# A change to a kernel

A Trainium2 kernel in raw Bass. Each change is traced through the code before it is run; then its result is given, and at the end why.

## The inputs

The reference program's inputs, by name, type and shape:

~~~text
x: float32 [128, 64, 128]
ctx_512: float32 [128, 64, 64]
fside_BxSxS_0: float32 [128, 64, 64]
L0_xattn_a_ln1_g: float32 [128]
L0_xattn_a_ln1_b: float32 [128]
L0_xattn_a_ln2_g: float32 [64]
L0_xattn_a_ln2_b: float32 [64]
L0_xattn_a_Wq: float32 [128, 128]
L0_xattn_a_bq: float32 [128]
L0_xattn_a_Wk: float32 [64, 128]
L0_xattn_a_bk: float32 [128]
L0_xattn_a_Wv: float32 [64, 128]
L0_xattn_a_bv: float32 [128]
L0_xattn_a_Wo: float32 [128, 128]
L0_xattn_a_bo: float32 [128]
L0_xattn_v_ln1_g: float32 [128]
L0_xattn_v_ln1_b: float32 [128]
L0_xattn_v_ln2_g: float32 [64]
L0_xattn_v_ln2_b: float32 [64]
L0_xattn_v_Wq: float32 [128, 128]
L0_xattn_v_bq: float32 [128]
L0_xattn_v_Wk: float32 [64, 128]
L0_xattn_v_bk: float32 [128]
L0_xattn_v_Wv: float32 [64, 128]
L0_xattn_v_bv: float32 [128]
L0_xattn_v_Wo: float32 [128, 128]
L0_xattn_v_bo: float32 [128]
L0_xattn_ln_g: float32 [128]
L0_xattn_ln_b: float32 [128]
L0_xattn_fc_W: float32 [128, 128]
L0_xattn_fc_b: float32 [128]
L1_xattn_Wq: float32 [128, 128]
L1_xattn_bq: float32 [128]
L1_xattn_Wk: float32 [64, 128]
L1_xattn_bk: float32 [128]
L1_xattn_Wv: float32 [64, 128]
L1_xattn_bv: float32 [128]
L1_xattn_Wo: float32 [128, 128]
L1_xattn_bo: float32 [128]
~~~

## The kernel

This version passes the check below. Parts that the changes do not touch are left out, as marked.

~~~python
import numpy as np
from contextlib import ExitStack
import concourse.bass as bass
from concourse import mybir
F32 = mybir.dt.float32
ACT = mybir.ActivationFunctionType
ALU = mybir.AluOpType
AX = mybir.AxisListType
BATCH, S, D, C, E = 128, 64, 128, 64, 128
P = 128
PAIRS = 4
GROUPS = BATCH // (2 * PAIRS)
DUOS = PAIRS // 2
SCALE = float(E) ** -0.5
EPS = 1e-5
EARLY = 2
AHEAD = 4
X_SLOTS, CT_SLOTS, OUT_SLOTS = GROUPS, 5, 3
CFN_SLOTS, RES_SLOTS, X1T_SLOTS, RSTD_SLOTS, Z_SLOTS, SLOTS = 4, 4, 4, 4, 3, 2
VAR1_ON_POOL = range(4, 13)
COLS128 = ["a_ln1_g", "a_ln1_b", "v_ln1_g", "v_ln1_b", "ln_g", "ln_b",
           "a_bq", "a_bk", "a_bv", "v_bq", "v_bk", "v_bv", "1_bq", "1_bk", "1_bv", "1_bo", "fc_b"]
COLS64 = ["a_ln2_g", "a_ln2_b", "v_ln2_g", "v_ln2_b"]
ROWS = ["a_bo", "v_bo"]
W_SCORE = ["a_Wq", "v_Wq"]
W128 = ["a_Wo", "v_Wo", "fc_W", "1_Wq", "1_WqT", "1_Wo"]
W64 = ["a_Wk", "a_Wv", "v_Wk", "v_Wv"]
WT = ["1_WkT", "1_WvT", "1_WvT"]
def landed(g, slots):
    return 16 * (g // slots + 1)
def need(eng, sem, value):
    if value > 0:
        eng.wait_ge(sem, min(value, GROUPS))
def attention_kernel(nc, x, cf, ct, w_score, w64, w128, wt, cols128, cols64, rows, out):
    with ExitStack() as ctx:
        def sb(name, shape):
            return ctx.enter_context(nc.sbuf_tensor(name, shape, F32))
        def sem(name):
            return ctx.enter_context(nc.semaphore(name))
        w_score_sb = sb("w_score_sb", [P, len(W_SCORE), 128])
        w64_sb = sb("w64_sb", [C, len(W64), 128])
        w128_sb = sb("w128_sb", [P, len(W128), 128])
        wt_sb = sb("wt_sb", [E, len(WT), C])
        cols128_sb = sb("cols128_sb", [P, len(COLS128)])
        cols64_sb = sb("cols64_sb", [C, len(COLS64)])
        rows_sb = sb("rows_sb", [1, len(ROWS), 128])
        ident = sb("ident", [P, P])
        centre128 = sb("centre128", [P, P])
        centre64 = sb("centre64", [C, C])
        ones = sb("ones", [P, P])
        part64 = sb("part64", [1, C])
        cols128_d = sb("cols128_d", [P, len(COLS128)])
        cols128_c = sb("cols128_c", [P, len(COLS128)])
        cols64_c = sb("cols64_c", [C, len(COLS64)])
        affine = {s: sb(f"affine_{s}", [P, P]) for s in ("a1", "v1", "ln")}
        affine.update({s: sb(f"affine_{s}", [C, C]) for s in ("a2", "v2")})
        wqT = {s: sb(f"wqT_{s}", [E, D]) for s in "av"}
        wkT = {s: sb(f"wkT_{s}", [E, C]) for s in "av"}
        wvT = {s: sb(f"wvT_{s}", [E, C]) for s in "av"}
        wk1T = sb("wk1T", [E, C + 1])
        fc_bias = sb("fc_bias", [D, 1])
        out1_bias = sb("out1_bias", [D, 1])
        row_bias = sb("row_bias", [D, 1])
        bq1 = sb("bq1", [E, 1])
        m0 = sb("m0", [D, 2 * C])
        w0 = sb("w0", [2 * C, D])
        w_fc = sb("w_fc", [D, D])
        m1 = sb("m1", [D, C + 1])
# ... lines 69 to 74 left out
        cf_sb = sb("cf_sb", [P, GROUPS, PAIRS, 2, C])
        ct_sb = sb("ct_sb", [C + 1, CT_SLOTS, DUOS, 2, 2, S])
        stats0 = sb("stats0", [P, GROUPS, 3 * PAIRS, 6])
        e_sum = sb("e_sum", [P, EARLY, 3 * PAIRS, 2])
# ... lines 79 to 131 left out
        def bank(name, shape):
            return ctx.enter_context(nc.psum_tensor(name, shape, F32))
        ps_z = bank("ps_z", [P, 512])
        ps_s = bank("ps_s", [P, 2, 512])
        ps_r = bank("ps_r", [P, 512])
        ps_d = bank("ps_d", [P, 512])
        ps_p = bank("ps_p", [P, 512])
        ps_g = bank("ps_g", [P, 2, 512])
        cols_in = sem("cols_in")
        first_weights_in = sem("first_weights_in")
        late_weights_in = sem("late_weights_in")
        x_in = [sem(f"x_in{g}") for g in range(GROUPS)]
        cf_in = [sem(f"cf_in{g}") for g in range(GROUPS)]
        ct_in = [sem(f"ct_in{s}") for s in range(CT_SLOTS)]
        out_stored = [sem(f"out_stored{s}") for s in range(OUT_SLOTS)]
        ct_ones_made = sem("ct_ones_made")
        zeros_made = sem("zeros_made")
        constants_made = sem("constants_made")
        scaled_made = sem("scaled_made")
        affines_made = sem("affines_made")
        folds_made = sem("folds_made")
# ... lines 153 to 173 left out
        e_sums_done, e_parts_done, e_x_var_done, e_cf_var_done = (
            sem(s) for s in ("e_sums_done", "e_parts_done", "e_x_var_done", "e_cf_var_done"))
        e_x_rstd_done, e_x_sr_done, e_x_shift_done = (
            sem(s) for s in ("e_x_rstd_done", "e_x_sr_done", "e_x_shift_done"))
# ... lines 178 to 183 left out
        LATE_LOADS = 3
        FOLDS = ["wqT_a", "wkT_a", "wqT_v", "wkT_v", "m0_a", "m0_v",
                 "wvT_a", "wvT_v", "fc_bias", "out1_bias", "w_fc", "m1", "w0_a", "w0_v", "w1", "bq1", "t1_bias"]
        LATE_FOLDS = ["wvT_a", "wvT_v", "fc_bias", "out1_bias", "row_bias", "w_fc", "m1", "w0_a", "w0_v", "w1",
                      "bq1", "t1_bias"]
        def upto(name):
            return FOLDS.index(name) + 1
        def upto_late(name):
            return LATE_FOLDS.index(name) + 1
        FOLD_PS = {"wqT_a": ps_r[:, 0:P], "wkT_a": ps_d[:, 0:P], "wqT_v": ps_p[:, 0:P], "wkT_v": ps_g[:, 0, 0:P],
# ... lines 194 to 198 left out
        def fold_ps(name):
            return FOLD_PS[name]
        def w(name):
            if name in W_SCORE:
                return w_score_sb[:, W_SCORE.index(name), :]
            return w128_sb[:, W128.index(name), :]
        def wc(name):
            return w64_sb[:, W64.index(name), :]
        def col(tile, name, names=COLS128):
            return tile[:, names.index(name):names.index(name) + 1]
        def row(name):
            return rows_sb[0:1, ROWS.index(name), :]
        def by_pair(ps):
            return ps.rearrange("p (a s) -> p a s", a=PAIRS)
        def by_batch(ps):
            return ps.rearrange("p (a b s) -> p a b s", a=PAIRS, b=2)
        LOW, HIGH = slice(0, C), slice(C, 2 * C)
        HALF = (LOW, HIGH)
        TILES = ((0, 0), (1, 1), (1, 0), (0, 1))
        XCOLS, CCOLS = slice(0, PAIRS), slice(PAIRS, 3 * PAIRS)
        def cfT_bank():
            return ps_s[:, 0, :]
        block = ctx.enter_context(nc.Block())
        @block.sync
        def _(sp):
            def load_x(g):
                sp.dma_start(x_sb[:, g, :, :], x[g, :, :, :]).then_inc(x_in[g], 16)
            def load_cf(g):
                sp.dma_start(cf_sb[:, g, :, :, :], cf[g, :, :, :, :]).then_inc(cf_in[g], 16)
            def load_ct(g):
                if g == 0:
                    sp.wait_ge(ct_ones_made, 1)
                need(sp, s1_made, g - CT_SLOTS + 1)
                sp.dma_start(ct_sb[0:C, g % CT_SLOTS, :, :, :, :], ct[g, :, :, :, :, :]
                             ).then_inc(ct_in[g % CT_SLOTS], 16)
            def store(g):
                sp.wait_ge(final_done, g + 1)
                sp.dma_start(out[g, :, :], out_sb[:, g % OUT_SLOTS, :]).then_inc(out_stored[g % OUT_SLOTS], 16)
            load_x(0)
            load_cf(0)
            load_x(1)
            load_cf(1)
            sp.dma_start(w128_sb[:, :, :], w128).then_inc(late_weights_in, 16)
            sp.dma_start(wt_sb[:, :, :], wt).then_inc(late_weights_in, 16)
            sp.dma_start(rows_sb[:, :, :], rows).then_inc(late_weights_in, 16)
            for g in range(2, GROUPS):
                if g >= AHEAD:
                    sp.wait_ge(cf_in[g - AHEAD], 16)
                load_x(g)
                load_cf(g)
                if g - 2 < CT_SLOTS:
                    load_ct(g - 2)
            for g in range(GROUPS):
                if CT_SLOTS + g < GROUPS:
                    load_ct(CT_SLOTS + g)
                store(g)
            for slot in range(OUT_SLOTS):
                sp.wait_ge(out_stored[slot], 16 * ((GROUPS - 1 - slot) // OUT_SLOTS + 1))
        @block.gpsimd
        def _(pool):
            pool.memset(ident[:, :], 0.0).then_inc(zeros_made, 1)
            pool.memset(ones[:, :], 1.0)
            pool.memset(part64[:, :], 1.0 / C)
            pool.memset(inv_n[:, 0:PAIRS], 1.0 / D)
            pool.memset(inv_n[:, PAIRS:3 * PAIRS], 1.0 / C)
            pool.memset(minus_half[:, :], -0.5)
            pool.wait_ge(zeros_made, 1)
            pool.affine_select(out=ident[:, :], in_=ident[:, :], compare_op=ALU.not_equal, fill=1.0,
                               base=0, pattern=[[-1, P]], channel_multiplier=1).then_inc(constants_made, 1)
            pool.wait_ge(constants_made, 1)
            def early_rstd_x(g):
                pool.wait_ge(e_x_var_done, g + 1)
                pool.tensor_tensor(rstd0[:, g, XCOLS], e_var[:, g, XCOLS], minus_half[:, XCOLS],
                                   ALU.pow).then_inc(e_x_rstd_done, 1)
            def early_shift_x(g):
                pool.wait_ge(e_x_rstd_done, g + 1)
                pool.tensor_tensor(e_sr[:, g, XCOLS], e_sum[:, g, XCOLS, 0], rstd0[:, g, XCOLS],
                                   ALU.mult).then_inc(e_x_sr_done, 1)
                pool.wait_ge(e_x_sr_done, g + 1)
                pool.tensor_scalar(shift0[:, g, XCOLS], e_sr[:, g, XCOLS], -0.5, 1.0, ALU.mult,
                                   ALU.add).then_inc(e_x_shift_done, 1)
            def early_rstd_cf(g):
                pool.wait_ge(e_cf_var_done, g + 1)
                pool.tensor_tensor(rstd0[:, g, CCOLS], e_var[:, g, CCOLS], minus_half[:, CCOLS],
                                   ALU.pow).then_inc(e_cf_rstd_done, 1)
            def early_shift_cf(g):
                pool.wait_ge(e_cf_rstd_done, g + 1)
                pool.tensor_tensor(e_sr[:, g, CCOLS], e_sum[:, g, CCOLS, 0], rstd0[:, g, CCOLS],
                                   ALU.mult).then_inc(e_cf_sr_done, 1)
                pool.wait_ge(e_cf_sr_done, g + 1)
                pool.tensor_scalar(shift0[:, g, CCOLS], e_sr[:, g, CCOLS], -0.5, 1.0, ALU.mult,
                                   ALU.add).then_inc(e_cf_shift_done, 1)
# ... lines 291 to 318 left out
            def shifts(g):
                n, slot = g - EARLY + 1, g % RSTD_SLOTS
                pool.wait_ge(rstd0_done, n)
                pool.tensor_tensor(st_sr[:, :], st_sum[:, g % SLOTS, :, 0], rstd0[:, slot, :],
                                   ALU.mult).then_inc(st_sr_done, 1)
                pool.wait_ge(st_sr_done, n)
                pool.tensor_scalar(shift0[:, slot, :], st_sr[:, :], -0.5, 1.0, ALU.mult,
                                   ALU.add).then_inc(shift0_done, 1)
            def of_cf(st, g):
                return (st[:, g % RSTD_SLOTS, CCOLS].rearrange("p (h a) -> p a h", h=2)
                        .unsqueeze(3).broadcast_to([P, PAIRS, 2, C]))
            def scale_cf(g):
                pool.wait_ge(cf_in[g], 16)
                pool.wait_ge(rstd0_done, g - EARLY + 1)
                need(pool, cfn_done, g - EARLY)
                pool.tensor_tensor(cf_scaled[:, :, :, :], cf_sb[:, g, :, :, :], of_cf(rstd0, g),
                                   ALU.mult).then_inc(cf_scaled_done, 1)
            def shift_cf(g):
                n = g - EARLY + 1
                pool.wait_ge(shift0_done, n)
                need(pool, mix0_made, g - CFN_SLOTS + 1)
                pool.wait_ge(cf_scaled_done, n)
                pool.tensor_tensor(cfn_sb[:, g % CFN_SLOTS, :, :, :], cf_scaled[:, :, :, :], of_cf(shift0, g),
                                   ALU.add).then_inc(cfn_done, 1)
# ... lines 343 to 345 left out
                pool.tensor_tensor(p1_m2[:, :], stats1[:, slot, :, 2], stats1[:, slot, :, 5], ALU.add)
                pool.tensor_tensor(p1_diff[:, :], stats1[:, slot, :, 1], stats1[:, slot, :, 4],
                                   ALU.subtract).then_inc(p1_sums_done, 1)
                pool.wait_ge(p1_sums_done, n)
                pool.tensor_tensor(p1_diff2[:, :], p1_diff[:, :], p1_diff[:, :], ALU.mult)
                pool.tensor_scalar(p1_within[:, :], p1_m2[:, :], 1.0 / D, EPS, ALU.mult,
                                   ALU.add).then_inc(p1_parts_done, 1)
                pool.wait_ge(p1_parts_done, n)
                pool.tensor_scalar(p1_between[:, :], p1_diff2[:, :], 0.25, 0.0, ALU.mult,
                                   ALU.add).then_inc(p1_between_done, 1)
                pool.wait_ge(p1_between_done, n)
                pool.tensor_tensor(p1_var[:, :], p1_within[:, :], p1_between[:, :],
                                   ALU.add).then_inc(p1_var_done, 1)
            def rstd_of_res(g):
                slot = g % SLOTS
                need(pool, x1_done, g - SLOTS + 1)
                if g in VAR1_ON_POOL:
                    pool.wait_ge(p1_var_done, VAR1_ON_POOL.index(g) + 1)
                    var = p1_var[:, :]
                else:
                    pool.wait_ge(v1_var_done, g + 1 - (len(VAR1_ON_POOL) if g > VAR1_ON_POOL[-1] else 0))
                    var = v1_var[:, slot, :]
                pool.tensor_tensor(rstd1[:, slot, :], var, minus_half[:, XCOLS], ALU.pow).then_inc(rstd1_done, 1)
            early_rstd_x(0)
            early_shift_x(0)
            early_rstd_cf(0)
            early_shift_cf(0)
            early_rstd_x(1)
            early_shift_x(1)
            early_rstd_cf(1)
            early_shift_cf(1)
            variances(2)
            rstds(2)
            shifts(2)
            scale_cf(2)
            shift_cf(2)
            variances(3)
            variances(4)
            rstds(3)
            shifts(3)
            rstds(4)
            scale_cf(3)
            rstd_of_res(0)
            shift_cf(3)
            shifts(4)
            variances(5)
            rstds(5)
# ... lines 393 to 451 left out
            shifts(14)
            scale_cf(13)
            rstd_of_res(9)
            variances(15)
            shift_cf(13)
            rstds(15)
            shifts(15)
            variance_res(10)
            scale_cf(14)
            rstd_of_res(10)
            shift_cf(14)
            variance_res(11)
            rstd_of_res(11)
            scale_cf(15)
            shift_cf(15)
            variance_res(12)
            rstd_of_res(12)
            rstd_of_res(13)
            rstd_of_res(14)
            rstd_of_res(15)
        @block.scalar
        def _(act):
            act.dma_start(cols128_sb[:, :], cols128).then_inc(cols_in, 16)
            act.dma_start(cols64_sb[:, :], cols64).then_inc(cols_in, 16)
            act.dma_start(w_score_sb[:, :, :], w_score).then_inc(first_weights_in, 16)
            act.dma_start(w64_sb[:, :, :], w64).then_inc(first_weights_in, 16)
            act.wait_ge(constants_made, 1)
            nc.scalar.activation(warm[:, :], ones[0:1, 0:1], ACT.Exp)
            def copy_fold(name, dst, src, scale=1.0, bias=None, done=late_folds_copied):
                act.wait_ge(folds_made, upto(name))
                if bias is None:
                    nc.scalar.mul(dst, src, scale).then_inc(done, 1)
                else:
                    nc.scalar.activation(dst, src, ACT.Identity, bias=bias, scale=scale).then_inc(done, 1)
            def copy_early_folds_1():
                act.wait_ge(scaled_made, 1)
                for s in "av":
                    copy_fold(f"wqT_{s}", wqT[s][:, :], fold_ps(f"wqT_{s}"), 1.0, col(cols128_d, f"{s}_bq"), folds_copied)
                    copy_fold(f"wkT_{s}", wkT[s][:, :], fold_ps(f"wkT_{s}")[:, 0:C], 1.0, col(cols128_c, f"{s}_bk"),
                              folds_copied)
            def copy_early_folds_2():
                copy_fold("m0_a", m0[:, 0:C], fold_ps("m0_a")[:, 0:C], SCALE, None, folds_copied)
                copy_fold("m0_v", m0[:, C:2 * C], fold_ps("m0_v")[:, 0:C], SCALE, None, folds_copied)
            def copy_late_folds_1():
                act.wait_ge(late_weights_in, 16 * LATE_LOADS)
                nc.scalar.copy(wk1T[:, C:C + 1], col(cols128_sb, "1_bk"))
                nc.scalar.copy(wk1T[:, 0:C], wt_sb[:, 0, :])
                copy_fold("wvT_a", wvT["a"][:, :], fold_ps("wvT_a")[:, 0:C], 1.0, col(cols128_c, "a_bv"))
                copy_fold("wvT_v", wvT["v"][:, :], fold_ps("wvT_v")[:, 0:C], 1.0, col(cols128_c, "v_bv"))
                copy_fold("fc_bias", fc_bias[:, :], fold_ps("fc_bias")[:, 0:1], 1.0, col(cols128_sb, "fc_b"))
                copy_fold("out1_bias", out1_bias[:, :], fold_ps("out1_bias")[:, 0:1], 1.0, col(cols128_sb, "1_bo"))
                act.wait_ge(late_folds_copied, upto_late("out1_bias"))
                nc.scalar.activation(row_bias[:, :], fc_bias[:, :], ACT.Identity, bias=out1_bias[:, :], scale=1.0
                                     ).then_inc(late_folds_copied, 1)
                copy_fold("w_fc", w_fc[:, :], fold_ps("w_fc"))
            def copy_late_folds_2():
                copy_fold("m1", m1[:, :], fold_ps("m1")[:, 0:C + 1], SCALE)
                copy_fold("w0_a", w0[0:C, :], fold_ps("w0_a")[0:C, :])
                copy_fold("w0_v", w0[C:2 * C, :], fold_ps("w0_v")[C:2 * C, :])
                copy_fold("w1", w1[:, :], fold_ps("w1"))
            def copy_bq1():
                copy_fold("bq1", bq1[:, :], fold_ps("bq1")[:, 0:1], -1.0, col(cols128_sb, "1_bq"))
            def copy_t1_bias():
                copy_fold("t1_bias", t1_bias[:, :], fold_ps("t1_bias")[0:C + 1, 0:1], SCALE)
            def z(g):
                slot = g % RSTD_SLOTS
                act.wait_ge(x_in[g], 16)
                if g < EARLY:
                    act.wait_ge(e_x_shift_done, g + 1)
                else:
                    act.wait_ge(shift0_done, g - EARLY + 1)
                need(act, zT_made, g - Z_SLOTS + 1)
                for p in range(PAIRS):
                    last = nc.scalar.activation(z_sb[:, g % Z_SLOTS, p, :], x_sb[:, g, p, :], ACT.Identity,
                                                bias=shift0[:, slot, p:p + 1], scale=rstd0[:, slot, p:p + 1])
                last.then_inc(z_done, 1)
            def copy_zT(g):
                act.wait_ge(zT_made, g + 1)
                need(act, t0_made, g - SLOTS + 1)
                nc.scalar.copy(zT_sb[:, g % SLOTS, :], ps_z[:, :]).then_inc(zT_copied, 1)
            def copy_cfT(g):
                act.wait_ge(cfT_made, g + 1)
                need(act, s0_made, g - SLOTS + 1)
                nc.scalar.copy(cfT_sb[:, g % SLOTS, :, :, :, :], cfT_bank().rearrange("p (u b v s) -> p u b v s", u=DUOS, b=2, v=2)
                               ).then_inc(cfT_copied, 1)
            def copy_t0(g):
                act.wait_ge(t0_made, g + 1)
                need(act, s0_made, g - SLOTS + 1)
                nc.scalar.copy(t0_sb[:, g % SLOTS, :, :, :], by_batch(ps_z[:, :])).then_inc(t0_copied, 1)
            def softmax0(g):
                act.wait_ge(diff0_done, g + 1)
                need(act, prob0_done, g - SLOTS + 1)
                nc.scalar.activation(exp0[:, g % SLOTS, :, :, :], diff0[:, g % SLOTS, :, :, :], ACT.Exp
                                     ).then_inc(exp0_done, 1)
            def copy_prob0T(g):
                act.wait_ge(prob0T_made, g + 1)
                need(act, mix0_made, g - SLOTS + 1)
                nc.scalar.copy(prob0T_sb[:, g % SLOTS, :, :, :, :],
                               ps_p[:, :].rearrange("p (h u b s) -> p h u b s", h=2, u=DUOS, b=2)
                               ).then_inc(prob0T_copied, 1)
            def copy_mix0(g):
                act.wait_ge(mix0_made, g + 1)
                need(act, out0_made, g - SLOTS + 1)
                nc.scalar.copy(mix0_sb[:, g % SLOTS, :, :, :, :].rearrange("p u v b s -> p v u (b s)"),
                               ps_g[:, :, 0:PAIRS * S].rearrange("p v (u t) -> p v u t", u=DUOS)
                               ).then_inc(mix0_copied, 1)
            def copy_resT(g):
                act.wait_ge(resT_made, g + 1)
                need(act, dense_made, g - SLOTS + 1)
                nc.scalar.copy(resT_sb[:, g % SLOTS, :], ps_r[:, :]).then_inc(resT_copied, 1)
            def copy_x1T(g):
                act.wait_ge(x1T_made, g + 1)
                need(act, final_done, g - X1T_SLOTS + 1)
                nc.scalar.activation(x1T_sb[:, g % X1T_SLOTS, :], ps_d[:, :], ACT.Identity, bias=row_bias[:, :]
                                     ).then_inc(x1T_copied, 1)
            def copy_t1(g):
                act.wait_ge(t1_made, g + 1)
                need(act, s1_made, g - SLOTS + 1)
                nc.scalar.activation(t1_sb[:, g % SLOTS, :, :, :], by_batch(ps_d[0:C + 1, :]), ACT.Identity,
                                     bias=t1_bias[:, :]).then_inc(t1_copied, 1)
            def softmax1(g):
                slot = g % SLOTS
                act.wait_ge(max1_done, g + 1)
                need(act, rsum1_done, g - SLOTS + 1)
                for p in range(PAIRS):
                    last = nc.scalar.activation(ps_r[:, p * S:(p + 1) * S], ps_r[:, p * S:(p + 1) * S], ACT.Exp,
                                                bias=minus_max1[:, slot, p:p + 1], accum_out=sum1[:, slot, p:p + 1])
                last.then_inc(exp1_done, 1)
            def copy_prob1T(g):
                act.wait_ge(prob1T_made, g + 1)
                need(act, mix1_made, g - SLOTS + 1)
                nc.scalar.copy(prob1T_sb[:, g % SLOTS, :, :, :].rearrange("p u b s -> p (u b s)"), ps_s[:, 0, 0:DUOS * P]
                               ).then_inc(prob1T_copied, 1)
            def copy_mix1(g):
                act.wait_ge(mix1_made, g + 1)
                need(act, out1_made, g - SLOTS + 1)
                nc.scalar.copy(mix1_sb[:, g % SLOTS, :, :, :].rearrange("p v b s -> p v (b s)"), ps_s[:, :, 0:P]
                               ).then_inc(mix1_copied, 1)
            copy_early_folds_1()
            z(0)
            copy_zT(0)
            copy_early_folds_2()
            z(1)
            copy_t0(0)
            copy_cfT(0)
            copy_zT(1)
            copy_late_folds_1()
            softmax0(0)
            copy_cfT(1)
            copy_t0(1)
            z(2)
            copy_late_folds_2()
            copy_prob0T(0)
            copy_bq1()
            softmax0(1)
            copy_mix0(0)
            copy_t1_bias()
            copy_cfT(2)
            copy_zT(2)
            copy_t0(2)
            copy_resT(0)
            copy_prob0T(1)
            z(3)
            copy_mix0(1)
            softmax0(2)
# ... lines 617 to 802 left out
            copy_mix1(15)
        @block.vector
        def _(dve):
            v = nc.vector
            def wide(ap):
                return ap.unsqueeze(3).broadcast_to([P, 2, PAIRS, S])
            def scores():
                return ps_s[:, :, 0:PAIRS * S].rearrange("p h (a s) -> p h a s", a=PAIRS)
            def stats_x(g):
                dve.wait_ge(x_in[g], 16)
                for p in range(PAIRS):
                    last = v.bn_stats(stats0[:, g, p, :], x_sb[:, g, p, :])
                last.then_inc(x_stats_done, 1)
            def stats_cf(g):
                dve.wait_ge(cf_in[g], 16)
                for h in range(2):
                    for p in range(PAIRS):
                        last = v.bn_stats(stats0[:, g, (1 + h) * PAIRS + p, :], cf_sb[:, g, p, h, :])
                last.then_inc(cf_stats_done, 1)
            def score_affines():
                dve.wait_ge(constants_made, 1)
                v.tensor_scalar_add(centre128[:, :], ident[:, :], -1.0 / D)
                v.tensor_scalar_add(centre64[:, :], ident[0:C, 0:C], -1.0 / C)
                dve.wait_ge(cols_in, 32)
                v.tensor_scalar_mul(cols128_d[:, :], cols128_sb[:, :], 1.0 / D)
                v.tensor_scalar_mul(cols128_c[:, :], cols128_sb[:, :], 1.0 / C)
                v.tensor_scalar_mul(cols64_c[:, :], cols64_sb[:, :], 1.0 / C).then_inc(scaled_made, 1)
                dve.wait_ge(scaled_made, 1)
                for name, s in (("a1", "a_ln1"), ("v1", "v_ln1")):
                    v.tensor_scalar(affine[name][:, :], centre128[:, :], col(cols128_sb, s + "_g"),
                                    col(cols128_d, s + "_b"), ALU.mult, ALU.add)
                for name, s in (("a2", "a_ln2"), ("v2", "v_ln2")):
                    last = v.tensor_scalar(affine[name][:, :], centre64[:, :], col(cols64_sb, s + "_g", COLS64),
                                           col(cols64_c, s + "_b", COLS64), ALU.mult, ALU.add)
                last.then_inc(affines_made, 1)
            def dense_affine():
                v.tensor_scalar_mul(affine["ln"][:, :], centre128[:, :], col(cols128_sb, "ln_g")
                                    ).then_inc(affines_made, 1)
            def early_variance(g, cols, size, count, done):
                half0, half1 = stats0[:, g, cols, 0:3], stats0[:, g, cols, 3:6]
                v.tensor_tensor(e_sum[:, g, cols, :], half0[:, :, 1:3], half1[:, :, 1:3], ALU.add)
                v.tensor_tensor(e_diff[:, g, cols], half0[:, :, 1], half1[:, :, 1],
                                ALU.subtract).then_inc(e_sums_done, 1)
                dve.wait_ge(e_sums_done, count)
                v.tensor_tensor(e_diff2[:, g, cols], e_diff[:, g, cols], e_diff[:, g, cols], ALU.mult)
                v.tensor_scalar(e_within[:, g, cols], e_sum[:, g, cols, 1], 1.0 / size, EPS, ALU.mult,
                                ALU.add).then_inc(e_parts_done, 1)
                dve.wait_ge(e_parts_done, count)
                v.scalar_tensor_tensor(e_var[:, g, cols], e_diff2[:, g, cols], 0.25, e_within[:, g, cols], ALU.mult,
                                       ALU.add).then_inc(done, 1)
            def early_variance_x(g):
                dve.wait_ge(x_stats_done, g + 1)
                early_variance(g, XCOLS, D, 2 * g + 1, e_x_var_done)
            def early_variance_cf(g):
                dve.wait_ge(cf_stats_done, g + 1)
                early_variance(g, CCOLS, C, 2 * g + 2, e_cf_var_done)
            def early_cfn(g):
                dve.wait_ge(cf_in[g], 16)
                dve.wait_ge(e_cf_shift_done, g + 1)
                for h in range(2):
                    for p in range(PAIRS):
                        at = (1 + h) * PAIRS + p
                        last = v.tensor_scalar(cfn_sb[:, g, p, h, :], cf_sb[:, g, p, h, :], rstd0[:, g, at:at + 1],
                                               shift0[:, g, at:at + 1], ALU.mult, ALU.add)
                last.then_inc(e_cfn_done, 1)
            def max_scores0(g):
                dve.wait_ge(s0_made, g + 1)
                v.tensor_reduce(max0[:, g % SLOTS, :, :], scores(), AX.X, ALU.max).then_inc(max0_done, 1)
            def diff_scores0(g):
                dve.wait_ge(max0_done, g + 1)
                need(dve, exp0_done, g - SLOTS + 1)
                v.tensor_tensor(diff0[:, g % SLOTS, :, :, :], scores(), wide(max0[:, g % SLOTS, :, :]),
                                ALU.subtract).then_inc(diff0_done, 1)
            def sum_exp0(g):
                dve.wait_ge(exp0_done, g + 1)
                v.tensor_reduce(sum0[:, g % SLOTS, :, :], exp0[:, g % SLOTS, :, :, :], AX.X, ALU.add
                                ).then_inc(sum0_done, 1)
            def recip_sum0(g):
                dve.wait_ge(sum0_done, g + 1)
                v.reciprocal(rsum0[:, g % SLOTS, :, :], sum0[:, g % SLOTS, :, :]).then_inc(rsum0_done, 1)
            def probs0(g):
                dve.wait_ge(rsum0_done, g + 1)
                need(dve, prob0T_made, g - SLOTS + 1)
                v.tensor_tensor(prob0[:, g % SLOTS, :, :, :], exp0[:, g % SLOTS, :, :, :],
                                wide(rsum0[:, g % SLOTS, :, :]), ALU.mult).then_inc(prob0_done, 1)
            def residual(g):
                dve.wait_ge(out0_made, g + 1)
                need(dve, resT_made, g - RES_SLOTS + 1)
                need(dve, x1_done, g - RES_SLOTS + 1)
                v.tensor_tensor(res_sb[:, g % RES_SLOTS, :, :], by_pair(ps_p[:, :]), x_sb[:, g, :, :],
                                ALU.add).then_inc(res_done, 1)
            def stats_res(g):
                dve.wait_ge(res_done, g + 1)
                if g - SLOTS in VAR1_ON_POOL:
                    dve.wait_ge(p1_sums_done, VAR1_ON_POOL.index(g - SLOTS) + 1)
                for p in range(PAIRS):
                    last = v.bn_stats(stats1[:, g % SLOTS, p, :], res_sb[:, g % RES_SLOTS, p, :])
                last.then_inc(stats1_done, 1)
            def variance_res(g):
                slot = g % SLOTS
                n = g + 1 - (len(VAR1_ON_POOL) if g > VAR1_ON_POOL[-1] else 0)
                dve.wait_ge(stats1_done, g + 1)
                v.tensor_tensor(v1_m2[:, :], stats1[:, slot, :, 2], stats1[:, slot, :, 5], ALU.add)
# ... lines 906 to 915 left out
            def x1(g):
                dve.wait_ge(dense_made, g + 1)
                dve.wait_ge(rstd1_done, g + 1)
                need(dve, x1T_made, g - SLOTS + 1)
                for p in range(PAIRS):
                    last = v.scalar_tensor_tensor(x1_sb[:, g % SLOTS, p, :], ps_d[:, p * D:(p + 1) * D],
                                                  rstd1[:, g % SLOTS, p:p + 1], res_sb[:, g % RES_SLOTS, p, :],
                                                  ALU.mult, ALU.add)
                last.then_inc(x1_done, 1)
            def max_scores1(g):
                dve.wait_ge(s1_made, g + 1)
                need(dve, exp1_done, g - SLOTS + 1)
                v.tensor_reduce(minus_max1[:, g % SLOTS, :], by_pair(ps_r[:, 0:PAIRS * S]), AX.X, ALU.max,
                                negate=True).then_inc(max1_done, 1)
            def recip_sum1(g):
                dve.wait_ge(exp1_done, g + 1)
                need(dve, prob1_done, g - SLOTS + 1)
                v.reciprocal(rsum1[:, g % SLOTS, :], sum1[:, g % SLOTS, :]).then_inc(rsum1_done, 1)
            def probs1(g):
                dve.wait_ge(rsum1_done, g + 1)
                need(dve, prob1T_made, g - SLOTS + 1)
                v.tensor_tensor(prob1[:, g % SLOTS, :, :], by_pair(ps_r[:, 0:PAIRS * S]),
                                rsum1[:, g % SLOTS, :].unsqueeze(2).broadcast_to([P, PAIRS, S]),
                                ALU.mult).then_inc(prob1_done, 1)
            def final(g):
                slot = g % OUT_SLOTS
                dve.wait_ge(out1_made, g + 1)
                if g >= OUT_SLOTS:
                    dve.wait_ge(out_stored[slot], landed(g - OUT_SLOTS, OUT_SLOTS))
                v.tensor_tensor(out_sb[:, slot, :].rearrange("p (u t) -> p u t", u=DUOS),
                                ps_g[:, :, 0:2 * P],
                                x1T_sb[:, g % X1T_SLOTS, :].rearrange("p (u t) -> p u t", u=DUOS),
                                ALU.add).then_inc(final_done, 1)
            v.memset(ct_sb[C:C + 1, :, :, :, :, :], 1.0).then_inc(ct_ones_made, 1)
            score_affines()
            stats_x(0)
            stats_cf(0)
            early_variance_x(0)
            stats_x(1)
            early_variance_cf(0)
            early_variance_x(1)
            stats_cf(1)
            dense_affine()
            early_variance_cf(1)
            stats_x(2)
            early_cfn(0)
            stats_cf(2)
            stats_x(3)
            early_cfn(1)
            max_scores0(0)
            stats_x(4)
            diff_scores0(0)
            stats_cf(3)
            sum_exp0(0)
            stats_x(5)
            recip_sum0(0)
            stats_cf(4)
            probs0(0)
            stats_x(6)
            max_scores0(1)
            diff_scores0(1)
            stats_cf(5)
            sum_exp0(1)
            stats_cf(6)
            recip_sum0(1)
            residual(0)
            probs0(1)
            stats_res(0)
            variance_res(0)
            max_scores0(2)
            stats_x(7)
            diff_scores0(2)
            x1(0)
            stats_cf(7)
            residual(1)
            sum_exp0(2)
            stats_res(1)
            recip_sum0(2)
            stats_x(8)
            probs0(2)
            max_scores0(3)
# ... lines 997 to 1001 left out
            stats_cf(9)
            stats_x(9)
            recip_sum1(0)
            residual(2)
            probs1(0)
            sum_exp0(3)
            stats_x(10)
            recip_sum0(3)
            probs0(3)
# ... lines 1011 to 1014 left out
            max_scores1(1)
            stats_x(11)
            sum_exp0(4)
            stats_x(12)
            x1(2)
            recip_sum0(4)
# ... lines 1021 to 1031 left out
            variance_res(3)
            stats_x(13)
            max_scores1(2)
            probs0(5)
# ... lines 1036 to 1044 left out
            recip_sum0(6)
            stats_x(14)
            probs0(6)
            stats_cf(12)
# ... lines 1049 to 1059 left out
            sum_exp0(7)
            stats_x(15)
            recip_sum0(7)
            stats_cf(15)
# ... lines 1064 to 1189 left out
        def _(pe):
            mm = nc.tensor.matmul
            def score_folds_1():
                pe.wait_ge(first_weights_in, 32)
                pe.wait_ge(affines_made, 1)
                for s in "av":
                    mm(fold_ps(f"wqT_{s}"), w(f"{s}_Wq"), affine[f"{s}1"][:, :], start=True, stop=True
                       ).then_inc(folds_made, 1)
                    mm(fold_ps(f"wkT_{s}")[:, 0:C], wc(f"{s}_Wk"), affine[f"{s}2"][:, :], start=True, stop=True
                       ).then_inc(folds_made, 1)
            def score_folds_2():
                for s in "av":
                    pe.wait_ge(folds_copied, upto(f"wkT_{s}"))
                    mm(fold_ps(f"m0_{s}")[:, 0:C], wqT[s][:, :], wkT[s][:, :], start=True, stop=True
                       ).then_inc(folds_made, 1)
            def late_folds_1():
                pe.wait_ge(affines_made, 2)
                pe.wait_ge(late_weights_in, 16 * LATE_LOADS)
                pe.wait_ge(folds_copied, upto("m0_a"))
                for s in "av":
                    mm(fold_ps(f"wvT_{s}")[:, 0:C], wc(f"{s}_Wv"), affine[f"{s}2"][:, :], start=True, stop=True
                       ).then_inc(folds_made, 1)
                mm(fold_ps("fc_bias")[:, 0:1], w("fc_W"), col(cols128_sb, "ln_b"), start=True, stop=True
                   ).then_inc(folds_made, 1)
                mm(fold_ps("out1_bias")[:, 0:1], w("1_Wo"), col(cols128_sb, "1_bv"), start=True, stop=True
                   ).then_inc(folds_made, 1)
                mm(fold_ps("w_fc"), affine["ln"][:, :], w("fc_W"), start=True, stop=True).then_inc(folds_made, 1)
            def late_folds_2():
                pe.wait_ge(late_folds_copied, upto_late("out1_bias"))
                mm(fold_ps("m1")[:, 0:C + 1], w("1_WqT"), wk1T[:, :], start=True, stop=True
                   ).then_inc(folds_made, 1)
                for s, half in zip("av", HALF):
                    dst = fold_ps(f"w0_{s}")[half, :]
                    mm(dst, wvT[s][:, :], w(f"{s}_Wo"), start=True, stop=False)
                    mm(dst, part64[:, :], row(f"{s}_bo"), start=False, stop=True).then_inc(folds_made, 1)
                mm(fold_ps("w1"), wt_sb[:, 1:3, :], w("1_Wo"), start=True, stop=True).then_inc(folds_made, 1)
            def fold_bq1():
                pe.wait_ge(late_folds_copied, upto_late("w_fc"))
                mm(fold_ps("bq1")[:, 0:1], w("1_Wq"), out1_bias[:, :], start=True, stop=True
                   ).then_inc(folds_made, 1)
            def fold_t1_bias():
                pe.wait_ge(late_folds_copied, upto_late("bq1"))
                mm(fold_ps("t1_bias")[0:C + 1, 0:1], wk1T[:, :], bq1[:, :], start=True, stop=True
                   ).then_inc(folds_made, 1)
            def bank_read(sem, count):
                if count > 0:
                    pe.wait_ge(sem, count)
            def zT(g, sem, count):
                pe.wait_ge(z_done, g + 1)
                bank_read(sem, count)
                for p in range(PAIRS):
                    last = nc.tensor.transpose(ps_z[:, p * P:(p + 1) * P], z_sb[:, g % Z_SLOTS, p, :], ident[:, :])
                last.then_inc(zT_made, 1)
            def cfT(g, sem, count):
                if g < EARLY:
                    pe.wait_ge(e_cfn_done, g + 1)
                else:
                    pe.wait_ge(cfn_done, g - EARLY + 1)
                bank_read(sem, count)
                for p in range(PAIRS):
                    last = nc.tensor.transpose(cfT_bank()[:, p * P:(p + 1) * P], cfn_sb[:, g % CFN_SLOTS, p, :, :],
                                               ident[:, :])
                last.then_inc(cfT_made, 1)
            def t0(g, sem, count):
                pe.wait_ge(zT_copied, g + 1)
                bank_read(sem, count)
                if g == 0:
                    pe.wait_ge(folds_copied, upto("m0_v"))
                mm(ps_z[:, :], m0[:, :], zT_sb[:, g % SLOTS, :], start=True, stop=True).then_inc(t0_made, 1)
            def s0(g, sem, count):
                pe.wait_ge(t0_copied, g + 1)
                pe.wait_ge(cfT_copied, g + 1)
                bank_read(sem, count)
                for u in range(DUOS):
                    for v in range(2):
                        p = 2 * u + v
                        for h, b in TILES:
                            last = mm(ps_s[HALF[b], h, p * S:(p + 1) * S], t0_sb[HALF[h], g % SLOTS, p, b, :],
                                      cfT_sb[HALF[h], g % SLOTS, u, b, v, :], start=True, stop=True)
                last.then_inc(s0_made, 1)
            def prob0T(g, sem, count):
                pe.wait_ge(prob0_done, g + 1)
                bank_read(sem, count)
                for h in range(2):
                    for u in range(DUOS):
                        at = (2 * h + u) * P
                        last = nc.tensor.transpose(ps_p[:, at:at + P], prob0[:, g % SLOTS, h, 2 * u:2 * u + 2, :],
                                                   ident[:, :])
                last.then_inc(prob0T_made, 1)
            def mix0(g, sem, count):
                pe.wait_ge(prob0T_copied, g + 1)
                bank_read(sem, count)
                for u in range(DUOS):
                    for b in range(2):
                        at = (2 * u + b) * S
                        for v, h in TILES:
                            last = mm(ps_g[HALF[h], v, at:at + S], cfn_sb[HALF[v], g % CFN_SLOTS, 2 * u + b, h, :],
                                      prob0T_sb[HALF[v], g % SLOTS, h, u, b, :], start=True, stop=True)
                last.then_inc(mix0_made, 1)
            def out0(g, sem, count):
                pe.wait_ge(mix0_copied, g + 1)
                bank_read(sem, count)
                for u in range(DUOS):
                    for v in range(2):
                        p = 2 * u + v
                        last = mm(ps_p[:, p * P:(p + 1) * P], mix0_sb[:, g % SLOTS, u, v, :, :], w0[:, :],
                                  start=True, stop=True)
                last.then_inc(out0_made, 1)
            def resT(g, sem, count):
                pe.wait_ge(res_done, g + 1)
                bank_read(sem, count)
                for p in range(PAIRS):
                    last = nc.tensor.transpose(ps_r[:, p * P:(p + 1) * P], res_sb[:, g % RES_SLOTS, p, :], ident[:, :])
                last.then_inc(resT_made, 1)
            def dense(g, sem, count):
                pe.wait_ge(resT_copied, g + 1)
                bank_read(sem, count)
                for p in range(PAIRS):
                    last = mm(ps_d[:, p * P:(p + 1) * P], resT_sb[:, g % SLOTS, p * P:(p + 1) * P], w_fc[:, :],
                              start=True, stop=True)
                last.then_inc(dense_made, 1)
            def x1T(g, sem, count):
                pe.wait_ge(x1_done, g + 1)
                bank_read(sem, count)
                for p in range(PAIRS):
                    last = nc.tensor.transpose(ps_d[:, p * P:(p + 1) * P], x1_sb[:, g % SLOTS, p, :], ident[:, :])
                last.then_inc(x1T_made, 1)
            def t1(g, sem, count):
                pe.wait_ge(x1T_copied, g + 1)
                bank_read(sem, count)
                mm(ps_d[0:C + 1, :], m1[:, :], x1T_sb[:, g % X1T_SLOTS, :], start=True, stop=True).then_inc(t1_made, 1)
            def s1(g, sem, count):
                pe.wait_ge(ct_in[g % CT_SLOTS], landed(g, CT_SLOTS))
                pe.wait_ge(t1_copied, g + 1)
                bank_read(sem, count)
                for u in range(DUOS):
                    for v in range(2):
                        p = 2 * u + v
                        for b in range(2):
                            last = mm(ps_r[HALF[b], p * S:(p + 1) * S], t1_sb[:, g % SLOTS, p, b, :],
                                      ct_sb[:, g % CT_SLOTS, u, b, v, :], start=True, stop=True)
                last.then_inc(s1_made, 1)
            def prob1T(g, sem, count):
                pe.wait_ge(prob1_done, g + 1)
                bank_read(sem, count)
                for u in range(DUOS):
                    last = nc.tensor.transpose(ps_s[:, 0, u * P:(u + 1) * P],
                                               prob1[:, g % SLOTS, 2 * u:2 * u + 2, :], ident[:, :])
                last.then_inc(prob1T_made, 1)
            def mix1(g, sem, count):
                pe.wait_ge(prob1T_copied, g + 1)
                bank_read(sem, count)
                for b in range(2):
                    for v, u in TILES:
                        last = mm(ps_s[HALF[u], v, b * S:(b + 1) * S], cf_sb[HALF[v], g, 2 * u + b, 0, :],
                                  prob1T_sb[HALF[v], g % SLOTS, u, b, :], start=True, stop=True)
                last.then_inc(mix1_made, 1)
            def out1(g, sem, count):
                pe.wait_ge(mix1_copied, g + 1)
                bank_read(sem, count)
                for u in range(DUOS):
                    last = mm(ps_g[:, u, 0:2 * P], w1[HALF[u], :], mix1_sb[HALF[u], g % SLOTS, :, :, :],
                              start=True, stop=True)
                last.then_inc(out1_made, 1)
            pe.wait_ge(constants_made, 1)
            score_folds_1()
            score_folds_2()
            zT(0, zT_copied, 0)
            late_folds_1()
            t0(0, zT_copied, 1)
            cfT(0, folds_copied, upto("m0_v"))
            zT(1, t0_copied, 1)
            s0(0, cfT_copied, 1)
            t0(1, zT_copied, 2)
            cfT(1, diff0_done, 1)
            late_folds_2()
            fold_bq1()
            s0(1, cfT_copied, 2)
            zT(2, t0_copied, 2)
            prob0T(0, late_folds_copied, upto_late("w0_v"))
            mix0(0, late_folds_copied, upto_late("bq1"))
            cfT(2, diff0_done, 2)
            fold_t1_bias()
            out0(0, prob0T_copied, 1)
            t0(2, zT_copied, 3)
            resT(0, late_folds_copied, upto_late("m1"))
            prob0T(1, res_done, 1)
            s0(2, cfT_copied, 3)
            mix0(1, mix0_copied, 1)
            dense(0, late_folds_copied, upto_late("t1_bias"))
            zT(3, t0_copied, 3)
            out0(1, prob0T_copied, 2)
            cfT(3, diff0_done, 3)
            x1T(0, x1_done, 1)
            t0(3, zT_copied, 4)
# ... lines 1385 to 1599 left out
            out1(15, final_done, 15)
def kernel(**inputs):
    from concourse import bacc
    from concourse.bass_utils import run_bass_kernel_spmd
    a = {k: np.asarray(v) for k, v in inputs.items()}
    def take(name):
        return a["L1_xattn_" + name[2:]] if name.startswith("1_") else a["L0_xattn_" + name]
    def by_pairs(t):
        t = t.reshape(GROUPS, PAIRS, 2 * S, t.shape[-1])
        return np.ascontiguousarray(t.transpose(0, 2, 1, 3))
    x, c, f = a["x"], a["ctx_512"], a["fside_BxSxS_0"]
    def by_keys(t):
        return np.ascontiguousarray(t.reshape(GROUPS, DUOS, 2, 2, S, -1).transpose(0, 2, 4, 1, 3, 5))
    c_groups = c.reshape(GROUPS, DUOS, 2, 2, S, C)
    arrays = {
        "x": by_pairs(x),
        "cf": by_keys(np.concatenate([c, f], axis=-1)).reshape(GROUPS, P, PAIRS, 2, C),
        "ct": np.ascontiguousarray(c_groups.transpose(0, 5, 1, 3, 2, 4)),
        "w_score": np.ascontiguousarray(np.stack([take(n) for n in W_SCORE], axis=1)),
        "w64": np.ascontiguousarray(np.stack([take(n) for n in W64], axis=1)),
        "w128": np.ascontiguousarray(np.stack(
            [take(n[:-1]).T if n.endswith("T") else take(n) for n in W128], axis=1)),
        "wt": np.ascontiguousarray(np.stack([take(n[:-1]).T for n in WT], axis=1)),
        "cols128": np.ascontiguousarray(np.stack([take(n) for n in COLS128], axis=1)),
        "cols64": np.ascontiguousarray(np.stack([take(n) for n in COLS64], axis=1)),
        "rows": np.ascontiguousarray(np.stack([take(n) for n in ROWS])[None]),
    }
    nc = bacc.Bacc("TRN2", target_bir_lowering=False, num_devices=1)
    args = [nc.dram_tensor(f"in_{n}", v.shape, mybir.dt.from_np(v.dtype), kind="ExternalInput").ap()
            for n, v in arrays.items()]
    out = nc.dram_tensor("out", (GROUPS, D, PAIRS * P), F32, kind="ExternalOutput").ap()
    attention_kernel(nc, *args, out)
    r = run_bass_kernel_spmd(nc, [{f"in_{n}": v for n, v in arrays.items()}], core_ids=[0])
    got = np.asarray(r.results[0]["out"]).reshape(GROUPS, D, PAIRS * P)
    return np.ascontiguousarray(got.transpose(0, 2, 1)).reshape(BATCH, S, D)
~~~

## The check

Each version is built for the chip and then run in the instruction-level simulator with its race detector on. The run must end, and the outputs must be finite and agree with the reference within bounds. A version can fail by a data race, a semaphore race, a deadlock, NaN or inf, wrong values, a read of memory that it has not written, or a refusal by the build. The simulator fills memory that was never written with NaN and refuses most reads of bytes that still belong to an earlier tile.

## Change 1, to the kernel above

~~~diff
--- before.py
+++ after.py
@@ -31,7 +31,7 @@
 def need(eng, sem, value):
     if value > 0:
         eng.wait_ge(sem, min(value, GROUPS))
-def attention_kernel(nc, x, cf, ct, w_score, w64, w128, wt, cols128, cols64, rows, out):
+def attention_kernel(nc, x, cf, ct, w_score, w64, w128, wt, cols128, rows, out):
     with ExitStack() as ctx:
         def sb(name, shape):
             return ctx.enter_context(nc.sbuf_tensor(name, shape, F32))
@@ -41,8 +41,8 @@
         w64_sb = sb("w64_sb", [C, len(W64), 128])
         w128_sb = sb("w128_sb", [P, len(W128), 128])
         wt_sb = sb("wt_sb", [E, len(WT), C])
-        cols128_sb = sb("cols128_sb", [P, len(COLS128)])
-        cols64_sb = sb("cols64_sb", [C, len(COLS64)])
+        cols128_sb = sb("cols128_sb", [P, len(COLS128) + len(COLS64)])
+        cols64_sb = cols128_sb[0:C, len(COLS128):]
         rows_sb = sb("rows_sb", [1, len(ROWS), 128])
         ident = sb("ident", [P, P])
         centre128 = sb("centre128", [P, P])
@@ -235,6 +235,7 @@
                 sp.wait_ge(final_done, g + 1)
                 sp.dma_start(out[g, :, :], out_sb[:, g % OUT_SLOTS, :]).then_inc(out_stored[g % OUT_SLOTS], 16)
             load_x(0)
+            sp.dma_start(w64_sb[:, :, :], w64).then_inc(first_weights_in, 16)
             load_cf(0)
             load_x(1)
             load_cf(1)
@@ -366,6 +367,8 @@
                     pool.wait_ge(v1_var_done, g + 1 - (len(VAR1_ON_POOL) if g > VAR1_ON_POOL[-1] else 0))
                     var = v1_var[:, slot, :]
                 pool.tensor_tensor(rstd1[:, slot, :], var, minus_half[:, XCOLS], ALU.pow).then_inc(rstd1_done, 1)
+            pool.memset(ct_sb[C:C + 1, :, :, :, :, :], 1.0).then_inc(ct_ones_made, 1)
+            pool.wait_ge(ct_ones_made, 1)
             early_rstd_x(0)
             early_shift_x(0)
             early_rstd_cf(0)
@@ -472,9 +475,7 @@
         @block.scalar
         def _(act):
             act.dma_start(cols128_sb[:, :], cols128).then_inc(cols_in, 16)
-            act.dma_start(cols64_sb[:, :], cols64).then_inc(cols_in, 16)
             act.dma_start(w_score_sb[:, :, :], w_score).then_inc(first_weights_in, 16)
-            act.dma_start(w64_sb[:, :, :], w64).then_inc(first_weights_in, 16)
             act.wait_ge(constants_made, 1)
             nc.scalar.activation(warm[:, :], ones[0:1, 0:1], ACT.Exp)
             def copy_fold(name, dst, src, scale=1.0, bias=None, done=late_folds_copied):
@@ -588,9 +589,9 @@
                 nc.scalar.copy(mix1_sb[:, g % SLOTS, :, :, :].rearrange("p v b s -> p v (b s)"), ps_s[:, :, 0:P]
                                ).then_inc(mix1_copied, 1)
             copy_early_folds_1()
+            copy_early_folds_2()
             z(0)
             copy_zT(0)
-            copy_early_folds_2()
             z(1)
             copy_t0(0)
             copy_cfT(0)
@@ -823,10 +824,10 @@
                 dve.wait_ge(constants_made, 1)
                 v.tensor_scalar_add(centre128[:, :], ident[:, :], -1.0 / D)
                 v.tensor_scalar_add(centre64[:, :], ident[0:C, 0:C], -1.0 / C)
-                dve.wait_ge(cols_in, 32)
-                v.tensor_scalar_mul(cols128_d[:, :], cols128_sb[:, :], 1.0 / D)
-                v.tensor_scalar_mul(cols128_c[:, :], cols128_sb[:, :], 1.0 / C)
-                v.tensor_scalar_mul(cols64_c[:, :], cols64_sb[:, :], 1.0 / C).then_inc(scaled_made, 1)
+                dve.wait_ge(cols_in, 16)
+                v.tensor_scalar_mul(cols128_d[:, :], cols128_sb[:, 0:len(COLS128)], 1.0 / D)
+                v.tensor_scalar_mul(cols128_c[:, :], cols128_sb[:, 0:len(COLS128)], 1.0 / C)
+                v.tensor_scalar_mul(cols64_c[:, :], cols64_sb, 1.0 / C).then_inc(scaled_made, 1)
                 dve.wait_ge(scaled_made, 1)
                 for name, s in (("a1", "a_ln1"), ("v1", "v_ln1")):
                     v.tensor_scalar(affine[name][:, :], centre128[:, :], col(cols128_sb, s + "_g"),
@@ -946,27 +947,26 @@
                                 ps_g[:, :, 0:2 * P],
                                 x1T_sb[:, g % X1T_SLOTS, :].rearrange("p (u t) -> p u t", u=DUOS),
                                 ALU.add).then_inc(final_done, 1)
-            v.memset(ct_sb[C:C + 1, :, :, :, :, :], 1.0).then_inc(ct_ones_made, 1)
             score_affines()
             stats_x(0)
+            early_variance_x(0)
             stats_cf(0)
-            early_variance_x(0)
+            early_variance_cf(0)
             stats_x(1)
-            early_variance_cf(0)
             early_variance_x(1)
+            dense_affine()
             stats_cf(1)
-            dense_affine()
+            early_cfn(0)
             early_variance_cf(1)
             stats_x(2)
-            early_cfn(0)
             stats_cf(2)
-            stats_x(3)
             early_cfn(1)
             max_scores0(0)
-            stats_x(4)
             diff_scores0(0)
+            stats_x(3)
             stats_cf(3)
             sum_exp0(0)
+            stats_x(4)
             stats_x(5)
             recip_sum0(0)
             stats_cf(4)
@@ -1351,13 +1351,18 @@
                     last = mm(ps_g[:, u, 0:2 * P], w1[HALF[u], :], mix1_sb[HALF[u], g % SLOTS, :, :, :],
                               start=True, stop=True)
                 last.then_inc(out1_made, 1)
+            def keep_busy(n):
+                for _ in range(n):
+                    mm(ps_z[:, 0:P], ident[:, :], ones[:, :], start=True, stop=True)
             pe.wait_ge(constants_made, 1)
+            keep_busy(8)
             score_folds_1()
             score_folds_2()
+            keep_busy(6)
             zT(0, zT_copied, 0)
-            late_folds_1()
             t0(0, zT_copied, 1)
             cfT(0, folds_copied, upto("m0_v"))
+            late_folds_1()
             zT(1, t0_copied, 1)
             s0(0, cfT_copied, 1)
             t0(1, zT_copied, 2)
@@ -1620,8 +1625,9 @@
         "w128": np.ascontiguousarray(np.stack(
             [take(n[:-1]).T if n.endswith("T") else take(n) for n in W128], axis=1)),
         "wt": np.ascontiguousarray(np.stack([take(n[:-1]).T for n in WT], axis=1)),
-        "cols128": np.ascontiguousarray(np.stack([take(n) for n in COLS128], axis=1)),
-        "cols64": np.ascontiguousarray(np.stack([take(n) for n in COLS64], axis=1)),
+        "cols128": np.ascontiguousarray(np.concatenate(
+            [np.stack([take(n) for n in COLS128], axis=1),
+             np.pad(np.stack([take(n) for n in COLS64], axis=1), ((0, P - C), (0, 0)))], axis=1)),
         "rows": np.ascontiguousarray(np.stack([take(n) for n in ROWS])[None]),
     }
     nc = bacc.Bacc("TRN2", target_bir_lowering=False, num_devices=1)
~~~

### Trace

1. The diff, hunk by hunk.
   - Signature: `cols64` dropped. `cols128_sb` grows from 17 to 21 columns, and `cols64_sb` becomes the view `cols128_sb[0:C, 17:]`.
   - SP: the `w64` load moves here from ACT, incrementing `first_weights_in`, between `load_x(0)` and `load_cf(0)`.
   - Pool: the memset of `ct_sb[64:65]` with `ct_ones_made` moves here from DVE, followed by a wait.
   - ACT: the `cols64` and `w64` loads go. `copy_early_folds_2` moves ahead of `z(0)`.
   - DVE: the `cols_in` wait falls to 16, and the scalings slice 17 columns.
   - DVE call order: statistics, variances, `early_cfn(0)`, `dense_affine`, `stats_x(3)` and `stats_x(4)` are reordered.
   - PE: `keep_busy` writes `ps_z[:, 0:128]` 8 and 6 times. `late_folds_1` moves behind `cfT(0)`.
   - Host: COLS64 is padded and concatenated onto COLS128.

2. Shapes of the merged columns. COLS64 stacks to [64, 4], padding by `P - C` = 64 rows gives [128, 4], and concatenation gives [128, 21], the shape of `cols128_sb`. Dictionary order is x, cf, ct, w_score, w64, w128, wt, cols128, rows, which matches the new signature. `col(cols64_sb, ..., COLS64)` slices an AP at column 0 to 3 of the view, hence 17 to 20 of the tensor, partitions 0 to 63. `col(cols128_sb, ...)` stays below 17. `cols128_d` has 17 columns and its source is `0:len(COLS128)`. All agree.

3. Is every column landed before use? One DMA now gives `cols_in` 16 in total, and DVE waits for 16. ACT and PE readers stand behind `scaled_made` or `affines_made`, which DVE raises after that wait. No printed wait still asks for 32.

4. `first_weights_in` is fed by two queues: `w_score` from ACT and `w64` from SP, 16 each. Could PE's `wait_ge(first_weights_in, 32)` pass on a partial mix? The total is exactly 32, so the value is reached only with both complete. The Trainium skill's DMA page warns that intermediate values say nothing about which bytes landed; 32 is the full sum, so that warning does not bite here.

5. `ct_ones_made`. Pool's memset writes partition 64 only, 5*2*2*2*64 = 2560 elements, in SBUF, legal for Pool. SP waits for 1 before `load_ct(0)`, and later `load_ct` calls follow in SP's order; `s1(g)` waits `ct_in`, so PE sees the ones through SP. The DMA destination is `0:C`, disjoint anyway. The DVE increment is removed, so the count stays 1. Pool reaches the memset after `constants_made`, with no dependency on SP.

6. `keep_busy` operands. `ident` is complete at `constants_made`. Is `ones` complete? Its memset precedes `affine_select` on Pool. Each Q7 core takes instructions in order and an instruction completes only when all eight are done, so the increment covers the memset. All 128x128 of `ones` is written. Output is 128 fp32 columns of one bank.

7. Does `keep_busy` destroy a fold? `wqT_a`, `wkT_a`, `wqT_v`, `wkT_v` sit in `ps_r`, `ps_d`, `ps_p`, `ps_g[:, 0]`. The banks of `m0_a` and `m0_v` are left out. In the previous order `zT(0, zT_copied, 0)` wrote all of `ps_z`, and ACT copied both m0 folds only after `copy_zT(0)`. A fold in `ps_z` would have been lost there, and that version gave right values. So neither is in `ps_z`. `zT(0)` later rewrites all 512 columns, on the same engine in order, before `copy_zT(0)` reads. `start=True` leaves nothing to accumulate.

8. ACT now copies `m0_a` as soon as `folds_made` is 5, while PE may be writing `m0_v` (it waits only `folds_copied` >= 4). This overlap is new: before, the copy came after `zT_made`. Do the two share a bank? The assignment lines are left out, but the waits constrain them. `cfT(0)` writes `ps_s[:, 0, :]` and waits for `m0_v` copied, which points to `m0_v` there. `late_folds_1` waits only for `m0_a` (5), and in the old order its writes could overlap ACT's copy of `m0_v`; so its banks exclude that of `m0_v`. A wait for 5 rather than the already held 4 points to a late fold reusing `m0_a`'s bank, so `m0_a` is apart from `m0_v`. Evidence from waits, not from the printed table; a small residue stays open.

9. `late_folds_1` behind `cfT(0)`. Could it overwrite the fresh `ps_z` or `ps_s[:, 0]`? In the old order, `t0(0)` and `cfT(0)` wrote those banks after the late folds and before ACT's `copy_late_folds_1`, so late folds held there would have been lost. They are elsewhere. `t0(0)` now forces `folds_copied` 6 first, stronger than the 5 it asks. `folds_made` still counts in FOLDS order, as `keep_busy`, `t0` and `cfT` do not touch it. ACT may be in `copy_t0(0)` or `copy_cfT(0)` meanwhile, on `ps_z` and `ps_s`.

10. Start-up cycle on ACT and PE. ACT copies 1 to 4; PE makes `m0_a` after 2 and `m0_v` after 4; ACT copies 5 and 6 without needing z. Then `z(0)`, `zT(0)`, `copy_zT(0)`, `z(1)`, `t0(0)`, `copy_t0(0)`, `cfT(0)`, `copy_cfT(0)`, then `late_folds_1` (affines 2, late weights 48), `zT(1)`, `copy_zT(1)`, and `copy_late_folds_1`. Every wait points to something earlier.

11. DVE and Pool. `e_sums_done` counts are x0=1, cf0=2, x1=3, cf1=4, and the new order keeps them. `early_cfn(0)` now precedes `early_variance_cf(1)` and waits `e_cf_shift_done` 1; Pool's first four calls need only `e_x_var_done` 1 and `e_cf_var_done` 1, both already produced. `early_cfn(1)` waits for 2, behind `early_variance_cf(1)`. `dense_affine` precedes `early_cfn(0)`, so PE gets `affines_made` 2. Its source `centre128` is covered by DVE's `scaled_made` wait.

12. Could delaying `stats_x(3)` and `stats_x(4)` close a cycle? `max_scores0(0)` needs `s0(0)`, which needs `z(1)`, `cfT(0)` and late weights, none of which uses groups 3 or 4. `sum_exp0(0)` needs `softmax0(0)`, standing before `z(2)` on ACT. Pool's `variances(2)` needs group 2 statistics, issued earlier. The body of `variances` is left out; `stats_cf(4)` already stood after `recip_sum0(0)`, and the x counts still rise 3, 4, 5. The middle (`stats_x(9)`) and last (`stats_x(15)`) are untouched. No cycle.

13. Weighing. No printed line yields a fault. The riskiest new access is ACT's read of `m0_a` beside PE's write of `m0_v`; the wait of `late_folds_1` on `upto("m0_a")` and that of `cfT(0)` on `upto("m0_v")` place them in different banks. The next riskiest, `keep_busy` into `ps_z`, closes on `zT(0, zT_copied, 0)`. The forecast is that it passes, with the hidden bank table as the remaining risk.

Verdict before the run: it passes the check (chance of passing: 90 in 100).

### Result

The version passed the check. It also gave the right result on a Trainium2 chip.

## Why change 1 passed

A near version failed with a data race:

~~~text
RaceCondition: Serialization hazard (Pool instruction with Q7 core 0 writing SBUF partitions 64-79 then Pool instruction with Q7 core 4 writing SBUF partitions 64-79): the earlier instruction is Pool instruction #13 and engine Pool is only synchronized with Pool instructions through #12 when the current instruction issues; two Q7 cores both reading, or both writing, the same 16 SBUF partitions at the same time can corrupt data and hang the Pool engine (seen on trn2 hardware). Make the Pool engine wait for the earlier instruction's completion before it issues the current one.
Earlier instruction:
[cut]
~~~

From that version to this one:

~~~diff
--- before.py
+++ after.py
@@ -369,4 +369,5 @@
                 pool.tensor_tensor(rstd1[:, slot, :], var, minus_half[:, XCOLS], ALU.pow).then_inc(rstd1_done, 1)
             pool.memset(ct_sb[C:C + 1, :, :, :, :, :], 1.0).then_inc(ct_ones_made, 1)
+            pool.wait_ge(ct_ones_made, 1)
             early_rstd_x(0)
             early_shift_x(0)
~~~

The easiest place to break is the memset moved to Pool. `pool.memset(ct_sb[C:C + 1, ...], 1.0)` starts at partition 64, and the Q7 cores are counted from the operand's start partition, so core 0 writes in partitions 64-79. The next Pool compute instruction is the `rstd0` write in `early_rstd_x(0)`. It starts at partition 0, so core 4 writes 64-79. The tensors differ, but the partitions are the same.

That instruction's own wait, `e_x_var_done`, is raised by DVE, whose chain no longer depends on the memset. Only `pool.wait_ge(ct_ones_made, 1)` holds Pool until the memset completes. On the other side, `pool.wait_ge(constants_made, 1)` stands before the memset and orders the `affine_select` from partition 0.

The near version lacks just the first of these waits. Its message names core 0 and then core 4 writing partitions 64-79, with Pool synchronized only through #12. The added wait can be met only by the memset and it removes the fault, so instruction #13 is the memset; the later one is the first Pool compute instruction after it, the `rstd0` write. The rule on two cores comes from the message. The GPSIMD page adds that consecutive Pool instructions are no barrier between cores. In the kernel before the change, this memset stood on DVE, so the pair did not exist.

The trace in hindsight. The pass was reached without its main risk. Step 5 called the memset "legal for Pool" and checked its bytes, its semaphore counts and its place after `constants_made`. It never compared the start at partition 64 with the start at 0 that follows, and step 1 merely listed the wait. Step 13 ranked the `m0_a` read as riskiest, while the near run shows the memset to be the place one line protects.

Step 11 is false in "Pool's first four calls need only e_x_var_done 1 and e_cf_var_done 1": they also wait for `e_x_rstd_done`, `e_x_sr_done`, `e_cf_rstd_done` and `e_cf_sr_done`, which Pool raises.

Steps 7 to 9 infer the banks from waits, since part of `FOLD_PS` is left out. The pass settles their doubt for the simulator, and the correct chip result shows no harm in that run. Step 12 leaned on the unseen `variances`.

To carry over. When a Pool memset or other compute instruction is added at a start partition other than its neighbours', check that Pool waits for completion on both sides of it, even where the tensors differ, because different Q7 cores can then touch the same 16 partitions.
